# Layer-1 unit order rotated, with its query projection split into halves and rescheduled

A Trainium2 kernel in Tile, reviewed for correctness before it was run.

## The reference

~~~python
import numpy as np
import jax
import jax.numpy as jnp
def _softmax(x, axis=-1):
    return jax.nn.softmax(x, axis=axis)
def _gelu(x):
    return jax.nn.gelu(x, approximate=True)
def _silu(x):
    return jax.nn.silu(x)
def _sigmoid(x):
    return jax.nn.sigmoid(x)
def _layernorm(x, axis=-1, eps=1e-05):
    m = jnp.mean(x, axis=axis, keepdims=True)
    v = jnp.var(x, axis=axis, keepdims=True)
    return (x - m) / jnp.sqrt(v + eps)
def _scatter_add(tgt, idx, src, axis=0):
    return tgt.at[idx].add(src)
def _segment_sum(src, seg, n):
    return jax.ops.segment_sum(src, seg, n)
kernel_name = 'mk_xattn_seq_d2_seqx_r4_f7166e'
def setup_inputs(seed: int=0):
    np.random.seed(seed)
    _w = jnp.asarray
    def _rec_inputs():
        import jax
        import jax.numpy as jnp
        _rk = jax.random.key(seed)
        x = -0.0001108 + 0.9999 * jax.random.normal(jax.random.fold_in(_rk, 1), (64, 256, 320), jnp.float32)
        _lenS = 256 - jax.random.randint(jax.random.fold_in(_rk, 7), (64,), 0, max(1, 256 // 4) + 1, jnp.int32)
        _lenS2 = 77 - jax.random.randint(jax.random.fold_in(_rk, 8), (64,), 0, max(1, 77 // 4) + 1, jnp.int32)
        _ctx_2048P = jax.random.normal(jax.random.fold_in(_rk, 11), (64, 16, 512), jnp.float32)
        _ctx_2048c = jax.random.dirichlet(jax.random.fold_in(_rk, 511), 0.3 * jnp.ones((16,), jnp.float32), (64, 77))
        _ctx_2048t = jnp.einsum('bsk,bkd->bsd', _ctx_2048c, _ctx_2048P)
        _ctx_2048t = _ctx_2048t * jax.lax.rsqrt(jnp.mean(jnp.square(_ctx_2048t)) + 1e-12) * 0.953939
        ctx_2048 = -0.000395056 + 1.00006 * (_ctx_2048t + 0.3 * jax.random.normal(jax.random.fold_in(_rk, 611), (64, 77, 512), jnp.float32))
        fside_S_0 = jax.random.uniform(jax.random.fold_in(_rk, 12), (256,), jnp.float32, 0.0, 0.999706)
        return (x, ctx_2048, fside_S_0)
    x, ctx_2048, fside_S_0 = _rec_inputs()
    def _L0_xattn_setup():
        import jax, jax.numpy as jnp
        import numpy as np
        NUM_HEADS = 20
        TEXT_LEN = 77
        IP_SCALE = 1.0
        def _attend(q, k, v, sm_scale):
            scores = jnp.einsum('bhsd,bhld->bhsl', q, k) * sm_scale
            probs = jax.nn.softmax(scores, axis=-1)
            return jnp.einsum('bhsl,bhld->bhsd', probs, v)
        def _split_heads(x, h):
            b, s, c = x.shape
            return x.reshape(b, s, h, c // h).transpose(0, 2, 1, 3)
        def _merge_heads(x):
            b, h, s, d = x.shape
            return x.transpose(0, 2, 1, 3).reshape(b, s, h * d)
        key = jax.random.key(seed)
        ks = jax.random.split(key, 8)
        B, S, C, CC, L = (8, 1024, 320, 512, TEXT_LEN + 4)
        sd_q = 1.0 / np.sqrt(C)
        sd_kv = 1.0 / np.sqrt(CC)
        return {'hidden_states': jax.random.normal(ks[0], (B, S, C), jnp.float32), 'encoder_hidden_states': jax.random.normal(ks[1], (B, L, CC), jnp.float32), 'Wq': jax.random.normal(ks[2], (C, C), jnp.float32) * sd_q, 'Wk': jax.random.normal(ks[3], (C, CC), jnp.float32) * sd_kv, 'Wv': jax.random.normal(ks[4], (C, CC), jnp.float32) * sd_kv, 'Wk_ip': jax.random.normal(ks[5], (C, CC), jnp.float32) * sd_kv, 'Wv_ip': jax.random.normal(ks[6], (C, CC), jnp.float32) * sd_kv, 'Wo': jax.random.normal(ks[7], (C, C), jnp.float32) * sd_q, 'bo': jnp.zeros((C,), jnp.float32)}
    _L0_xattn_all = _L0_xattn_setup()
    _L0_xattn_in = {k: v for k, v in _L0_xattn_all.items() if k in ('Wq', 'Wk', 'Wv', 'Wk_ip', 'Wv_ip', 'Wo', 'bo')}
    del _L0_xattn_all
    def _L1_xattn_setup():
        import jax, jax.numpy as jnp
        import numpy as np
        HEADS = 20
        NUM_TOKENS = 4
        IP_SCALE = 1.0
        SEM_SCALE = 0.5
        RESCALE = 1.0
        EPS = 1e-12
        def _l2norm(x, axis=-1):
            n = jnp.sqrt(jnp.sum(x * x, axis=axis, keepdims=True))
            return x / jnp.maximum(n, EPS)
        key = jax.random.key(seed)
        ks = jax.random.split(key, 10)
        B, S, C = (2, 256, 320)
        T, E = (81, 512)
        inp = {'hidden_states': jax.random.normal(ks[0], (B, S, C), jnp.float32), 'encoder_hidden_states': jax.random.normal(ks[1], (B, T, E), jnp.float32), 'spatial_mask': jax.random.uniform(ks[2], (S,), jnp.float32), 'W_q': jax.random.normal(ks[3], (C, C), jnp.float32) * C ** (-0.5), 'W_k': jax.random.normal(ks[4], (E, C), jnp.float32) * E ** (-0.5), 'W_v': jax.random.normal(ks[5], (E, C), jnp.float32) * E ** (-0.5), 'W_k_ip': jax.random.normal(ks[6], (E, C), jnp.float32) * E ** (-0.5), 'W_v_ip': jax.random.normal(ks[7], (E, C), jnp.float32) * E ** (-0.5), 'W_out': jax.random.normal(ks[8], (C, C), jnp.float32) * C ** (-0.5), 'b_out': jnp.zeros((C,), jnp.float32)}
        return inp
    _L1_xattn_all = _L1_xattn_setup()
    _L1_xattn_in = {k: v for k, v in _L1_xattn_all.items() if k in ('W_q', 'W_k', 'W_v', 'W_k_ip', 'W_v_ip', 'W_out', 'b_out')}
    del _L1_xattn_all
    return {'x': x, 'ctx_2048': ctx_2048, 'fside_S_0': fside_S_0, 'L0_xattn_Wq': _L0_xattn_in['Wq'], 'L0_xattn_Wk': _L0_xattn_in['Wk'], 'L0_xattn_Wv': _L0_xattn_in['Wv'], 'L0_xattn_Wk_ip': _L0_xattn_in['Wk_ip'], 'L0_xattn_Wv_ip': _L0_xattn_in['Wv_ip'], 'L0_xattn_Wo': _L0_xattn_in['Wo'], 'L0_xattn_bo': _L0_xattn_in['bo'], 'L1_xattn_W_q': _L1_xattn_in['W_q'], 'L1_xattn_W_k': _L1_xattn_in['W_k'], 'L1_xattn_W_v': _L1_xattn_in['W_v'], 'L1_xattn_W_k_ip': _L1_xattn_in['W_k_ip'], 'L1_xattn_W_v_ip': _L1_xattn_in['W_v_ip'], 'L1_xattn_W_out': _L1_xattn_in['W_out'], 'L1_xattn_b_out': _L1_xattn_in['b_out']}
def reference(x, ctx_2048, fside_S_0, L0_xattn_Wq, L0_xattn_Wk, L0_xattn_Wv, L0_xattn_Wk_ip, L0_xattn_Wv_ip, L0_xattn_Wo, L0_xattn_bo, L1_xattn_W_q, L1_xattn_W_k, L1_xattn_W_v, L1_xattn_W_k_ip, L1_xattn_W_v_ip, L1_xattn_W_out, L1_xattn_b_out):
    import jax
    import jax.numpy as jnp
    def _L0_xattn_ref(hidden_states, encoder_hidden_states, Wq, Wk, Wv, Wk_ip, Wv_ip, Wo, bo):
        import jax, jax.numpy as jnp
        import numpy as np
        NUM_HEADS = 20
        TEXT_LEN = 77
        IP_SCALE = 1.0
        def _attend(q, k, v, sm_scale):
            scores = jnp.einsum('bhsd,bhld->bhsl', q, k) * sm_scale
            probs = jax.nn.softmax(scores, axis=-1)
            return jnp.einsum('bhsl,bhld->bhsd', probs, v)
        def _split_heads(x, h):
            b, s, c = x.shape
            return x.reshape(b, s, h, c // h).transpose(0, 2, 1, 3)
        def _merge_heads(x):
            b, h, s, d = x.shape
            return x.transpose(0, 2, 1, 3).reshape(b, s, h * d)
        residual = hidden_states
        B, S, C = hidden_states.shape
        H = NUM_HEADS
        D = C // H
        sm_scale = 1.0 / jnp.sqrt(jnp.asarray(D, hidden_states.dtype))
        text = encoder_hidden_states[:, :TEXT_LEN, :]
        ip = encoder_hidden_states[:, TEXT_LEN:, :]
        q = _split_heads(hidden_states @ Wq.T, H)
        k = _split_heads(text @ Wk.T, H)
        v = _split_heads(text @ Wv.T, H)
        out_text = _merge_heads(_attend(q, k, v, sm_scale))
        k_ip = _split_heads(ip @ Wk_ip.T, H)
        v_ip = _split_heads(ip @ Wv_ip.T, H)
        out_ip = _merge_heads(_attend(q, k_ip, v_ip, sm_scale))
        out = out_text + IP_SCALE * out_ip
        out = out @ Wo.T + bo
        return out + residual
    def _L1_xattn_ref(hidden_states, encoder_hidden_states, spatial_mask, W_q, W_k, W_v, W_k_ip, W_v_ip, W_out, b_out):
        import jax, jax.numpy as jnp
        import numpy as np
        HEADS = 20
        NUM_TOKENS = 4
        IP_SCALE = 1.0
        SEM_SCALE = 0.5
        RESCALE = 1.0
        EPS = 1e-12
        def _l2norm(x, axis=-1):
            n = jnp.sqrt(jnp.sum(x * x, axis=axis, keepdims=True))
            return x / jnp.maximum(n, EPS)
        B, S, C = hidden_states.shape
        H = HEADS
        Dh = C // H
        attn_scale = Dh ** (-0.5)
        residual = hidden_states
        text_ehs = encoder_hidden_states[:, :-NUM_TOKENS]
        ip_ehs = encoder_hidden_states[:, -NUM_TOKENS:]
        def heads(x):
            return x.reshape(B, -1, H, Dh).transpose(0, 2, 1, 3)
        q = heads(hidden_states @ W_q)
        k_t = heads(text_ehs @ W_k)
        v_t = heads(text_ehs @ W_v)
        scores_t = jnp.einsum('bhsd,bhtd->bhst', q, k_t) * attn_scale
        probs_t = jax.nn.softmax(scores_t, axis=-1)
        text_out = jnp.einsum('bhst,bhtd->bhsd', probs_t, v_t)
        text_out = text_out.transpose(0, 2, 1, 3).reshape(B, S, C)
        k_ip = heads(ip_ehs @ W_k_ip)
        v_ip = heads(ip_ehs @ W_v_ip)
        attn_scores = jnp.einsum('bhsd,bhnd->bhsn', q, k_ip) * attn_scale
        qsem = jnp.einsum('bhst,bte->bhse', probs_t, text_ehs)
        qsem = _l2norm(qsem)
        ip_n = _l2norm(ip_ehs)
        sem = jnp.einsum('bhse,bne->bhsn', qsem, ip_n)
        sem = jax.lax.stop_gradient(sem)
        fused = attn_scores + SEM_SCALE * sem
        probs_ip = jax.nn.softmax(fused, axis=-1)
        probs_ip = probs_ip * spatial_mask[None, None, :, None]
        ip_out = jnp.einsum('bhsn,bhnd->bhsd', probs_ip, v_ip)
        ip_out = ip_out.transpose(0, 2, 1, 3).reshape(B, S, C)
        out = text_out + IP_SCALE * ip_out
        out = out @ W_out + b_out
        out = out + residual
        return out / RESCALE
    x = _L0_xattn_ref(x, ctx_2048, L0_xattn_Wq, L0_xattn_Wk, L0_xattn_Wv, L0_xattn_Wk_ip, L0_xattn_Wv_ip, L0_xattn_Wo, L0_xattn_bo)
    x = _L1_xattn_ref(x, ctx_2048, fside_S_0, L1_xattn_W_q, L1_xattn_W_k, L1_xattn_W_v, L1_xattn_W_k_ip, L1_xattn_W_v_ip, L1_xattn_W_out, L1_xattn_b_out)
    return x
_drawn_inputs = setup_inputs
def setup_inputs(seed=0):
    import zlib
    import numpy as np
    out = dict(_drawn_inputs(seed))
    spreads = {'L0_xattn_bo': (0.0, 0.1), 'L1_xattn_b_out': (0.0, 0.1)}
    factors = {}
    for name, (base, spread) in spreads.items():
        noise = np.random.default_rng([zlib.crc32(name.encode()), seed]).standard_normal(out[name].shape)
        drawn = base * np.exp(spread * noise) if base else spread * noise
        out[name] = jnp.asarray(drawn.astype(out[name].dtype))
    for name, factor in factors.items():
        out[name] = (out[name] * factor).astype(out[name].dtype)
    return out
~~~

## The kernel before

This version passed the check below.

Parts that the change does not touch are left out, as marked.

~~~python
from contextlib import ExitStack
import concourse.bass as bass
import concourse.tile as tile
from concourse import mybir
from concourse.masks import make_identity
from concourse._compat import with_exitstack
F32 = mybir.dt.float32
AF = mybir.ActivationFunctionType
ALU = mybir.AluOpType
AX = mybir.AxisListType
PSUM = bass.MemoryType.PSUM
H = 20
D = 16
C = 320
E = 512
S = 256
T = 77
NIP = 4
TT = T - NIP
P = 128
KE = E // P
PAD = 32
CP = H * PAD
HALF = 64
GV = T + D + 1
M = 64
GR = GV - M
R0, R1 = T - M, TT - M
QR = 32
SLOTS = H + 4
UNITS = ((0, 0), (0, 1), (1, 0), (1, 1), (2, 0))
PLACES = (0, 24, 8, 32, 16)
HT = H - 4
NU = 2 * len(UNITS)
LAG = NU + 3
SCALE = D**-0.5
SEM = 0.5
EPS = 1e-12
def keep_order(tc, first):
    before = {}
    kept = {mybir.EngineType.PE, mybir.EngineType.Activation, mybir.EngineType.DVE, mybir.EngineType.Pool}
    for n, ins in enumerate(list(tc.nc.cur_bb.bb.instructions)):
        if ins.engine not in kept and not (ins.engine == mybir.EngineType.SP and n < first):
            continue
        if ins.engine in before:
            tc.add_manual_dep(
# ... lines 47 to 52 left out
def tile_two_cross_attentions(ctx: ExitStack, tc: tile.TileContext, a: dict, out: bass.AP):
    nc = tc.nc
    x_in, c_in, cip_in = a["x"], a["ctx"], a["ctx_ip"]
    NB = x_in.shape[1] // S
    NP = NB // 2
    S2 = 2 * S
    const = ctx.enter_context(tc.tile_pool(name="const", bufs=1))
    big = ctx.enter_context(tc.tile_pool(name="big", bufs=2))
    sp = ctx.enter_context(tc.tile_pool(name="sp", bufs=2))
    small = ctx.enter_context(tc.tile_pool(name="small", bufs=4))
    psc = ctx.enter_context(tc.tile_pool(name="psc", bufs=1, space=PSUM))
    dram = ctx.enter_context(tc.tile_pool(name="dram", bufs=1, space=bass.MemoryType.DRAM))
    ptr = ctx.enter_context(tc.tile_pool(name="ptr", bufs=2, space=PSUM))
    pms = ctx.enter_context(tc.tile_pool(name="pms", bufs=2, space=PSUM))
    def load_chan(name, queue):
        w = const.tile([P, 4, C], F32, tag=name, name=name)
        nc.vector.memset(w[HALF:, 2, :], 0.0)
        nc.vector.memset(w[:HALF, 3, :], 0.0)
        queue.dma_start(w[:, :2, :], a[name][: 2 * P, :].rearrange("(i p) c -> p i c", p=P))
        for b in range(2):
            queue.dma_start(w[b * HALF : (b + 1) * HALF, 2 + b, :], a[name][2 * P :, :])
        return w
    def load_out(name, queue):
        w = const.tile([P, 4, C], F32, tag=name, name=name)
        nc.vector.memset(w[HALF:, 2, :], 0.0)
        nc.vector.memset(w[:HALF, 3, :], 0.0)
        rows = a[name].rearrange("(h d) c -> h d c", d=PAD)[:, :D, :]
        for i in range(2):
            queue.dma_start(w[:, i, :], rows[8 * i : 8 * i + 8])
        for b in range(2):
            queue.dma_start(w[b * HALF : (b + 1) * HALF, 2 + b, :], rows[HT:])
        return w
    def load_ctx_weight(name, queue, into=None):
        w = const.tile([P, KE, C], F32, tag=name, name=name) if into is None else into
        queue.dma_start(w, a[name].rearrange("(k p) c -> p k c", p=P))
        return w
    def load_bias(name, queue):
        w = const.tile([P, 3], F32, tag=name, name=name)
        queue.dma_start(w[:, :2], a[name][: 2 * P, :].rearrange("(i p) o -> p (i o)", p=P))
        for b in range(2):
            queue.dma_start(w[b * HALF : (b + 1) * HALF, 2:], a[name][2 * P :, :])
        return w
    cts, xts = {}, {}
    def load_context(p):
        ct = cts[p] = big.tile([P, KE, 2, T], F32, tag="ct", name=f"ct{p}", bufs=3)
# ... lines 98 to 101 left out
    def channels(tag, name, bufs):
        t = big.tile([P, 2 * S2 + S], F32, tag=tag, name=name, bufs=bufs)
# ... lines 104 to 112 left out
    def load_rows(i):
        r0 = i * P
        n = min(P, NB * T - r0)
        cf = cfs[i] = sp.tile([P, KE, P], F32, tag="cf", name=f"cf{i}")
# ... lines 117 to 119 left out
    wk = [const.tile([P, KE, 2 * P], F32, tag=f"wk{l}", name=f"wk{l}") for l in range(2)]
    wk_last = const.tile([P, KE, P], F32, tag="wk_last", name="wk_last")
# ... lines 122 to 132 left out
    wkip = big.tile([P, KE, C], F32, tag="x", name="wkip", bufs=4)
    wvip = big.tile([P, KE, C], F32, tag="x", name="wvip", bufs=4)
    cip = big.tile([P, 2 * S2 + S], F32, tag="aT1", name="cip", bufs=1)
    cip = cip[:, : KE * NIP * NB].rearrange("p (k t) -> p k t", k=KE)
    smask = const.tile([P, 2], F32, tag="smask", name="smask")
# ... lines 138 to 151 left out
    ident = const.tile([P, P], F32, tag="ident", name="ident")
    make_identity(nc, ident)
    ones = const.tile([P, P], F32, tag="ones", name="ones")
    nc.vector.memset(ones, 1.0)
    def blocks(name, rows, n, width):
        m = const.tile([P, n], F32, tag=name, name=name)
# ... lines 158 to 173 left out
    rest1 = const.tile([P, 4, 2], F32, tag="rest1", name="rest1")
# ... lines 175 to 183 left out
    gv = [const.tile([P, 3, 4, GV], F32, tag=f"gv{b}", name=f"gv{b}") for b in range(2)]
    gr = [const.tile([P, 3, 2, GR], F32, tag=f"gr{b}", name=f"gr{b}") for b in range(2)]
# ... lines 186 to 191 left out
    v_rest = [const.tile([P, C], F32, tag=f"v_rest{b}", name=f"v_rest{b}") for b in range(2)]
    g_rest = [const.tile([P, R0], F32, tag=f"g_rest{b}", name=f"g_rest{b}") for b in range(2)]
    for t in (*v_rest, *g_rest):
        nc.vector.memset(t, 0.0)
    parts1 = [const.tile([P, 5, 2, M], F32, tag=f"parts1{i}", name=f"parts1{i}") for i in range(3)]
    for t in parts1:
        nc.vector.memset(t[:, 4], 0.0)
    vip_rows = dram.tile([NIP * NB, C], F32, tag="vip_rows", name="vip_rows")
    v_rows = {}
    kipT = const.tile([P, 3, NIP * NB], F32, tag="kipT", name="kipT")
    rip = const.tile([P, NIP * NB], F32, tag="rip", name="rip")
    def image_keys(i):
        ps = pms.tile([P, 512], F32, tag="ms", name=f"kip_ps{i}")
# ... lines 205 to 211 left out
    def image_rows():
        for r0 in range(0, NIP * NB, P):
            n = min(P, NIP * NB - r0)
            ps = pms.tile([P, 512], F32, tag="ms", name=f"vip_ps{r0}")
# ... lines 216 to 219 left out
            rows = small.tile([P, C], F32, tag="vm", name=f"vip_rows{r0}", bufs=1)
            nc.scalar.copy(rows[:n], ps[:n, :C])
            nc.sync.dma_start(vip_rows[r0 : r0 + n, :], rows[:n])
    def image_norms():
        sq = wkip.rearrange("p k c -> p (k c)")[:, : KE * NIP * NB].rearrange("p (k t) -> p k t", k=KE)
        nc.vector.tensor_mul(sq, cip, cip)
        ps = pms.tile([P, 512], F32, tag="ms", name="ss_ps")
# ... lines 227 to 232 left out
    def keys(l, p, i):
        nt = (T, TT)[l]
        if i == 0:
            kTs[l] = big.tile([P, 2, 2, T], F32, tag=f"kT{l}", name=f"kT{l}_{p}", bufs=1)
        ps = pms.tile([P, 512], F32, tag="ms", name=f"k_ps{l}_{p}_{i}")
# ... lines 238 to 243 left out
    def last_keys(p):
        ps = pms.tile([P, 512], F32, tag="ms", name=f"kl_ps{p}")
# ... lines 246 to 248 left out
        for l in range(2):
            nt = (T, TT)[l]
            kl = kls[l, p] = big.tile([P, 2, T], F32, tag=f"kl{l}", name=f"kl{l}_{p}", bufs=1 + l)
# ... lines 252 to 259 left out
    def keys_by_head(l, p, b):
        kbd = kbds[l, b] = big.tile([P, 3, 2, T], F32, tag=f"kbd{l}", name=f"kbd{l}_{p}_{b}")
# ... lines 262 to 268 left out
    def value_rows(i, l):
        n = min(P, NB * T - i * P)
        if l == 0:
            stage[i] = sp.tile([P, 2, C], F32, tag="vs", name=f"vs{i}", bufs=1)
        ps = pms.tile([P, 512], F32, tag="ms", name=f"v_ps{l}_{i}")
# ... lines 274 to 276 left out
        if l:
            v_rows[i] = dram.tile([P, 2, C], F32, tag="v_rows", name=f"v_rows{i}", bufs=8)
            nc.sync.dma_start(v_rows[i][:n], stage[i][:n])
            if (i + 2) * P < NB * T:
                load_rows(i + 2)
    def from_rows(to, l, p, b, t0, t1):
        r0 = (2 * p + b) * T
        at, end = r0 + t0, r0 + t1
# ... lines 285 to 292 left out
    def values(l, p, b):
        nt = (T, TT)[l]
        rem = nt - M
        vm = small.tile([P, C], F32, tag="vm", name=f"vm{l}_{p}_{b}", bufs=1)
        vr = v_rest[b] if l else small.tile([8 * rem, C], F32, tag="vr", name=f"vr{p}_{b}", bufs=1)
# ... lines 298 to 303 left out
    def place_values(l, p, b):
# ... lines 305 to 335 left out
        v0, vr0 = v0s[b] = (
            small.tile([P, H // 2, 2, D], F32, tag="v0", name=f"v0_{p}_{b}", bufs=2),
            small.tile([8 * rem, SLOTS, D], F32, tag="vr0", name=f"vr0_{p}_{b}", bufs=2),
# ... lines 339 to 355 left out
    def image_values(p, b):
        n, r0 = HT * NIP, (2 * p + b) * NIP
        vip = vips[p, b] = big.tile([n, 2 * P], F32, tag="vip", name=f"vip{p}_{b}", bufs=3)
# ... lines 359 to 364 left out
    def last_image_values(p, b):
        r0 = (2 * p + b) * NIP
        v = vips[p, b, "last"] = small.tile([P, NIP, HALF], F32, tag="vlast", name=f"vlast{p}_{b}", bufs=1)
        nc.sync.dma_start(v, vip_rows[r0 : r0 + NIP, 2 * P :].unsqueeze(0).broadcast_to([P, NIP, HALF]))
    grams = {}
    def gram(p, b):
        ct = cts[p]
        ps = pms.tile([P, 512], F32, tag="ms", name=f"g_ps{p}_{b}")
        for k in range(KE):
            nc.tensor.matmul(ps[:TT, :T], ct[:, k, b, :TT], ct[:, k, b, :], start=(k == 0), stop=(k == KE - 1))
        r = rip[:TT, (2 * p + b) * NIP : (2 * p + b + 1) * NIP]
        g = small.tile([P, T], F32, tag="gram", name=f"gram{p}_{b}", bufs=2)
        rows = small.tile([TT, R0], F32, tag="gram_rest", name=f"gram_rest{p}_{b}", bufs=2)
        nc.scalar.copy(g[:M, :M], ps[:M, :M])
        nc.scalar.copy(rows, ps[:TT, M:T])
        nc.gpsimd.tensor_mul(rows[:, R1:], rows[:, R1:], r)
        nc.gpsimd.tensor_scalar_mul(g[:M, M:TT], rows[:M, :R1], 2.0)
# ... lines 382 to 398 left out
    def halves(name, w, src):
        main, last = src
        ps = [pms.tile([P, 2, S], F32, tag="ms", name=f"{name}_{b}") for b in range(2)]
        for b in range(2):
            for k in range(2):
                for m in range(2):
                    nc.tensor.matmul(
                        ps[b][:, m, :], w[:, k, m * P : (m + 1) * P], main[:, k, b * S : (b + 1) * S],
                        start=(k == 0 and m == 0), stop=False,
                    )
        def rest():
            for m in range(2):
                for b in range(2):
                    rows = slice(b * HALF, (b + 1) * HALF)
                    nc.tensor.matmul(
                        ps[b][:, m, :], w[rows, 2 + b, m * P : (m + 1) * P], last[rows, :],
                        start=False, stop=(m == 1),
                    )
            return ps
        return rest
    held = {}
    def queries(l, p, m):
        main, last = xts[p]
        ps = pms.tile([P, 512], F32, tag="ms", name=f"q_ps{l}_{p}_{m}")
        if m < 2:
            q = qs[l, p, m] = big.tile([P, S2], F32, tag=f"q{l}{m}", name=f"q{l}_{p}_{m}", bufs=1)
            c = slice(m * P, (m + 1) * P)
            for i in range(2):
                nc.tensor.matmul(ps, wq[l][:, i, c], main[:, i, :], start=(i == 0), stop=False)
            for b in range(2):
                nc.tensor.matmul(ps[:, b * S : (b + 1) * S], wq[l][:, 2 + b, c], last, start=False, stop=(b == 1))
            nc.scalar.copy(q, ps)
            return
        to = [ps[s * HALF : (s + 1) * HALF, :S].rearrange("p (b t) -> p b t", b=2) for s in range(2)]
        for i in range(2):
            for s in range(2):
                nc.tensor.matmul(
                    to[s], wq[l][:, i, C - HALF :],
                    main[:, i, :].rearrange("p (b s t) -> p b s t", b=2, s=2)[:, :, s, :],
                    start=(i == 0), stop=False,
                )
        for b in range(2):
            for s in range(2):
                nc.tensor.matmul(
                    to[s][:, b, :], wq[l][:, 2 + b, C - HALF :], last[:, s * P : (s + 1) * P],
                    start=False, stop=(b == 1),
                )
        q = qs[l, p, 2] = big.tile([P, 2, P], F32, tag=f"q{l}2", name=f"q{l}_{p}_2", bufs=1)
        nc.scalar.copy(q.rearrange("p b t -> p (b t)"), ps[:, :S])
    def first_queries(p):
        rest = halves(f"q_ps0_{p}", wq[0], xts[p])
        def end():
            ps = rest()
            q = big.tile([P, 2, S2], F32, tag="q0", name=f"q0_{p}")
            for m in range(2):
                qs[0, p, m] = q[:, m, :]
            return [lambda b=b: nc.scalar.copy(q[:, :, b * S : (b + 1) * S], ps[b]) for b in range(2)]
        held["q"] = end
    def project(l, p):
        rest = halves(f"o_ps{l}_{p}", wo[l], aTs[l, p])
        def end():
            ps = rest()
            def out_of(m):
                to = xts[p][0][:, m, :]
                for b in range(2):
                    t = to[:, b * S : (b + 1) * S]
                    nc.vector.scalar_tensor_tensor(t, ps[b][:, m, :], bo[l][:, m : m + 1], t, ALU.add, ALU.add)
                if l:
                    nc.sync.dma_start(out[m * P : (m + 1) * P, p * S2 : (p + 1) * S2], to)
            return [lambda m=m: out_of(m) for m in range(2)]
        held["o"] = end
    def project_last(l, p):
        (main, last), to = aTs[l, p], xts[p][1]
        ps = pms.tile([P, 512], F32, tag="ms", name=f"o_ps{l}_{p}_2")[:, :S]
        c0, t0 = 2 * P, p * S2
        for k in range(3):
            for b in range(2):
                nc.tensor.matmul(
                    ps[b * HALF : (b + 1) * HALF, :], wo[l][:, k + b * (k == 2), c0:],
                    main[:, k, b * S : (b + 1) * S] if k < 2 else last, start=(k == 0), stop=(k == 2),
                )
        nc.vector.scalar_tensor_tensor(to, ps, bo[l][:, 2:], to, ALU.add, ALU.add)
        if l:
            for b in range(2):
                nc.sync.dma_start(out[c0:, t0 + b * S : t0 + (b + 1) * S], to[b * HALF : (b + 1) * HALF, :])
    stats = {}
    ws, pts = {}, {}
    def eight(t, u):
        return t[:, PLACES[u] : PLACES[u] + 8].rearrange("p (r e) ... -> p r e ...", e=2)
    SEM0 = 4 * T
    def scores(ps, start, stop, l, p, b, u):
        part, s = UNITS[u]
        q, kbd, t0 = qs[l, p, part], kbds[l, b], b * S + s * P
        for r in range(4):
            rows = slice(r * QR, (r + 1) * QR)
            nc.tensor.matmul(
                ps[:, r, 2 * T * l : 2 * T * (l + 1)], q[rows, b, :] if part == 2 else q[rows, t0 : t0 + P],
                kbd[rows, part].rearrange("p e t -> p (e t)"), start=start, stop=stop,
            )
    def shifted(ps, l, p, b, u):
        nt = (T, TT)[l]
        name = f"{l}_{p}_{b}{u}"
        if l and u == 0:
            stats[p, b] = (
                small.tile([P, 2 * H, NIP], F32, tag="att", name=f"att{p}_{b}", bufs=3),
                big.tile([P, 2 * H, NIP + D + 1], F32, tag="sums", name=f"sums{p}_{b}", bufs=3),
                small.tile([P, 2 * H], F32, tag="nrm", name=f"nrm{p}_{b}", bufs=3),
            )
        sc = ps[:, :, 2 * T * l : 2 * T * (l + 1)].rearrange("p r (e t) -> p r e t", t=T)
        mx = small.tile([P, 4, 2], F32, tag="mx", name=f"mx{name}")
        nc.vector.tensor_reduce(mx, sc[:, :, :, :nt], AX.X, ALU.max)
        w = ws[l] = sp.tile([P, 4, 2, T], F32, tag=f"w{l}", name=f"w{name}", bufs=2 - l)
# ... lines 511 to 513 left out
    def exponential(l, g, p, b, u):
        w = ws[l]
        if not l:
            nc.scalar.activation(w, w, AF.Exp, scale=SCALE)
            return
        two = ws[l] = parts1[g % 3]
        nc.scalar.activation(two[:, :4].rearrange("p (e a) j t -> p (a j) e t", e=2), w[:, :, :, :M], AF.Exp, scale=SCALE)
# ... lines 521 to 524 left out
    def rests(two):
        r = two[:, 4].rearrange("p j (a c) -> p (j a) c", c=QR)
        return r[:, :, : 2 * R1].rearrange("p r (e t) -> p r e t", e=2)
    def normalize(g):
        w = ws[0]
        sm = small.tile([P, 4, 2], F32, tag="sm", name=f"sm{g}")
        nc.vector.tensor_reduce(sm, w, AX.X, ALU.add)
        nc.vector.reciprocal(sm, sm)
        two = ws[0] = sp.tile([P, 8 * T], F32, tag="parts0", name=f"parts0_{g}")
        w, sm = (t.rearrange("p j g ... -> p (j g) ...") for t in (w, sm))
        for t0, t1 in ((0, M), (M, T)):
            nc.gpsimd.tensor_tensor(
                two[:, 8 * t0 : 8 * t1].rearrange("p (h t) -> p h t", h=8), w[:, :, t0:t1],
                sm.unsqueeze(2).broadcast_to([P, 8, t1 - t0]), ALU.mult,
            )
    def transposed(l, p, b, u, w):
        n = P if l else 8 * R0
        part, s = UNITS[u]
        flat = w.rearrange("p i j t -> p (i j t)") if l else w
        ps = ptr.tile([P, 4, P], F32, tag="tr", name=f"tr{l}_{p}_{b}{u}")
        pr = ptr.tile([P, 4, P], F32, tag="tr", name=f"rtr{l}_{p}_{b}{u}")
        for i in range(4):
            nc.tensor.transpose(ps[:, i, :], flat[:, i * P : (i + 1) * P], ident)
        nc.tensor.transpose(pr[:n, 0, :], flat[:, 4 * P : 4 * P + n], ident)
        if l:
            pts[1] = (
                sp.tile([P, 4, P], F32, tag="pt1", name=f"pt1_{p}_{b}_{u}"),
                sp.tile([n, P], F32, tag="pr1", name=f"pr1_{p}_{b}_{u}"),
            )
            nc.scalar.copy(pts[1][0], ps)
            nc.scalar.copy(pts[1][1], pr[:n, 0, :])
            return
        if part == 2:
            pt, rt = pts[0, 2, b] = (
                sp.tile([P, 2, S], F32, tag="pt2", name=f"pt2_{p}_{b}"),
                sp.tile([n, P], F32, tag="pr2", name=f"pr2_{p}_{b}"),
            )
            nc.scalar.copy(
                pt.rearrange("p l (s t) -> p s l t", s=2), ps.rearrange("p (s l) t -> p s l t", s=2)
            )
            nc.scalar.copy(rt, pr[:n, 0, :])
            return
        if s == 0:
            pts[0, part] = (
                sp.tile([P, 4, S], F32, tag="pt0", name=f"pt0_{p}_{b}_{part}"),
                sp.tile([n, S], F32, tag="pr0", name=f"pr0_{p}_{b}_{part}"),
            )
        pt, rt = pts[0, part]
        nc.scalar.copy(pt[:, :, s * P : (s + 1) * P], ps)
        nc.scalar.copy(rt[:, s * P : (s + 1) * P], pr[:n, 0, :])
    def keep_busy(n, pool=ptr, tag="tr"):
        if n:
            ps = pool.tile([P, 4, P], F32, tag=tag, name=f"busy{len(busy)}")
            busy.append(n)
            for i in range(n):
                nc.tensor.transpose(ps[:, i % 4, :], ident, ident)
    busy = []
    def semantics(ps, start, stop, p, b, u, rows):
        part, _ = UNITS[u]
        pt, rt = rows
        for i in range(4):
            for j in range(2):
                half_rows = slice(j * M, (j + 1) * M)
                at = SEM0 + i // 2 * GV
                nc.tensor.matmul(
                    ps[:, i % 2 * 2 + j, at : at + GV], pt[half_rows, i, :], gv[b][half_rows, part, i, :],
                    start=start and i < 2, stop=False,
                )
        for r in range(4):
            quarter = slice(r * QR, (r + 1) * QR)
            nc.tensor.matmul(
                ps[:, r, SEM0 : SEM0 + 2 * GV].rearrange("p (e d) -> p e d", d=GV)[:, :, M:],
                rt[quarter, :], gr[b][quarter, part], start=False, stop=stop,
            )
    def by_block(ps):
        return ps[:, :, SEM0 : SEM0 + 2 * GV].rearrange("p r (e t) -> p r e t", t=GV)
    def weighted(ps, p, b, u, w):
        sm = by_block(ps)
        prod = sp.tile([P, 4, 2, TT], F32, tag="prod", name=f"prod{p}_{b}{u}", bufs=1)
# ... lines 604 to 606 left out
        nc.vector.tensor_tensor(prod[:, :, :, M:], sm[:, :, :, M:TT], rests(w), ALU.mult)
        return prod
    def attend(p, b, part):
        if (0, p) not in aTs:
            aTs[0, p] = channels("aT0", f"aT0_{p}", 1)
        main, last = aTs[0, p]
        ps = pms.tile([P, 2, S], F32, tag="ms", name=f"pv{p}_{b}_{part}")
        both = b == 1 and part == 1
        def heads(to, b, pair, pt, start):
            nc.tensor.matmul(
                to, v0s[b][0][:, pair].rearrange("p e d -> p (e d)"), pt, start=start, stop=False
            )
        def rest(to, b, slot, rt, stop):
            nc.tensor.matmul(
                to, v0s[b][1][:, slot : slot + 2].rearrange("p e d -> p (e d)"), rt, start=False, stop=stop
            )
        rows = [slice(j * PAD, (j + 1) * PAD) for j in range(4)]
        pt, rt = pts[0, part]
        for j in range(4):
            heads(ps[rows[j], 0, :], b, 4 * part + j, pt[:, j, :], True)
        for j in range(4):
            rest(ps[rows[j], 0, :], b, 2 * (4 * part + j), rt, not both)
        if both:
            for j in range(4):
                heads(ps[rows[j], 1, :], j // 2, 8 + j % 2, pts[0, 2, j // 2][0][:, j % 2, :], False)
            for s in range(2):
                for j in range(4):
                    rest(
                        ps[rows[j], 1, s * P : (s + 1) * P], j // 2, HT + 4 * s + 2 * (j % 2),
                        pts[0, 2, j // 2][1], s == 1,
                    )
        nc.scalar.copy(main[:, part, b * S : (b + 1) * S], ps[:, 0, :])
        if both:
            nc.scalar.copy(last, ps[:, 1, :])
    lasts = {}
    def text_output(p, b):
        sums = stats[p, b][1]
        rec = small.tile([P, 2 * H], F32, tag="rec", name=f"rec{p}_{b}", bufs=2)
        nc.vector.reciprocal(rec, sums[:, :, NIP + D])
        an = big.tile([P, 2, HT, D], F32, tag="an", name=f"an{p}_{b}", bufs=1)
        if b == 0:
            lasts[p] = big.tile([P, 2, 2, H - HT, D], F32, tag="an_last", name=f"an_last{p}", bufs=1)
        by_head(an, lasts[p][:, :, b], sums[:, :, NIP : NIP + D], rec)
        return an
    def text_transposed(p, b):
        an = made["an"]
        if b == 0:
            aTs[1, p] = channels("aT1", f"aT1_{p}", 1)
        main = aTs[1, p][0]
        for s in range(2):
            ps = ptr.tile([P, 4, P], F32, tag="tr", name=f"atr{p}_{b}{s}")
            t = an[:, s].rearrange("p h d -> p (h d)")
            for i in range(2):
                nc.tensor.transpose(ps[:, i, :], t[:, i * P : (i + 1) * P], ident)
            t0 = b * S + s * P
            nc.scalar.copy(main[:, :, t0 : t0 + P], ps[:, :2])
    def last_image_outputs(p, b):
        v = vips[p, b, "last"].rearrange("p t (h d) -> p t h d", d=D)
        w, to = weights[p, b, "last"], lasts[p][:, :, b]
        part = [P, 2, H - HT, D]
        for t in range(NIP):
            prod = small.tile(part, F32, tag="ip_last", name=f"ip_last{p}_{b}{t}", bufs=1)
            nc.gpsimd.tensor_tensor(
                prod, v[:, t].unsqueeze(1).broadcast_to(part), w[:, :, :, t].unsqueeze(3).broadcast_to(part), ALU.mult
            )
            nc.gpsimd.tensor_add(to, to, prod)
    def last_transposed(p):
        ps = pms.tile([P, 512], F32, tag="ms", name=f"ltr{p}")
        for s in range(2):
            nc.tensor.transpose(
                ps[:, s * P : (s + 1) * P], lasts[p][:, s].rearrange("p b h d -> p (b h d)"), ident
            )
        nc.scalar.copy(aTs[1, p][1], ps[:, :S])
    one = const.tile([P, 1], F32, tag="one", name="one")
    def by_head(to, last, t, factor):
        n = t.shape[2]
        for out, at in ((to[:, 0], 0), (last, HT), (to[:, 1], H + 4)):
# ... lines 684 to 694 left out
    def image_least(p, b):
        total = stats[p, b][1][:, :, NIP + D]
        t = least[p, b] = small.tile([P, 2 * H], F32, tag="least", name=f"least{p}_{b}", bufs=1)
# ... lines 698 to 705 left out
    def image_scores(p, b):
        att, sums, r = stats[p, b]
        num = nums[p, b] = small.tile(full, F32, tag="num", name=f"num{p}_{b}", bufs=2)
# ... lines 709 to 711 left out
    def image_shifted(p, b):
        num = nums[p, b]
        most = small.tile([P, 2 * H], F32, tag="most", name=f"most{p}_{b}", bufs=1)
# ... lines 715 to 718 left out
    def image_weights(p, b):
        num = nums[p, b]
        m = small.tile([P, 2, H], F32, tag="imx", name=f"imx{p}_{b}", bufs=1)
# ... lines 722 to 725 left out
        to = weights[p, b] = small.tile([P, 2, HT, NIP], F32, tag="iw", name=f"iw{p}_{b}", bufs=2)
        last = weights[p, b, "last"] = small.tile(
            [P, 2, H - HT, NIP], F32, tag="iw_last", name=f"iw_last{p}_{b}", bufs=1
        )
        by_head(to, last, num, r)
    weights = {}
    def image_transposed(p):
        n = HT * NIP
        ps = ptr.tile([P, 4, P], F32, tag="tr", name=f"itr{p}")
        for b in range(2):
            w = weights[p, b].rearrange("p s h t -> p s (h t)")
            for s in range(2):
                nc.tensor.transpose(ps[:n, 2 * b + s, :], w[:, s], ident)
        wT = big.tile([n, S2], F32, tag="iwT", name=f"iwT{p}", bufs=1)
        nc.scalar.copy(wT, ps[:n].rearrange("p j t -> p (j t)"))
        return wT
    def image_attend(p):
        wT = made["wT"]
        both = [pms.tile([P, 512], F32, tag="ms", name=f"ipv{p}_{i}") for i in range(2)]
        for b in range(2):
            for i in range(2):
                rows = slice(i * QR, (i + 1) * QR)
                nc.tensor.matmul(
                    both[i][:, b * S : (b + 1) * S], vips[p, b][rows, i * P : (i + 1) * P],
                    wT[rows, b * S : (b + 1) * S], start=True, stop=True,
                )
        def out_of(i):
            main = aTs[1, p][0]
            if p == NP - 1:
                nc.vector.tensor_add(main[:, i, :], both[i], main[:, i, :])
                return
            nc.scalar.copy(t[:, i, :], both[i])
            if i:
                nc.gpsimd.tensor_add(main, t, main)
        t = big.tile([P, 2, S2], F32, tag="ip_out", name=f"ip_out{p}", bufs=1)
        return [lambda i=i: out_of(i) for i in range(2)]
    made = {}
    def fillers(k, p):
        f = ([], [], [], [])
        def add(half, q, fn, *args):
            if 0 <= q < NP:
                f[half].append((fn, args))
        if k == 0:
# ... lines 769 to 777 left out
            add(2, p - 1, values, 1, p - 1, 0)
        elif k == 1:
            if p == 0:
                for l in range(2):
                    add(l, p, value_rows, 1, l)
                add(1, p, place_values, 0, p, 0)
            add(0, p, queries, 0, p, 2)
            add(1, p - 1, project, 0, p - 1)
            add(1, p - 2, last_image_values, p - 2, 0)
            add(1, p - 1, place_gram, 0)
            add(1, p, keys_by_head, 0, p, 1)
            add(1, p - 1, keys_by_head, 1, p - 1, 0)
        elif k == 2:
            if p == 0:
                for i in range(2):
                    add(0, p, keys, 1, p, i)
            add(0, p - 1, project_last, 0, p - 1)
            add(1, p + 1, load_x, p + 1)
            add(1, p - 1, queries, 1, p - 1, 0)
            add(1, p - 1, place_values, 1, p - 1, 0)
            add(1, p, values, 0, p, 1)
        elif k == 3:
            add(0, p + 1, load_context, p + 1)
            add(0, p - 1, queries, 1, p - 1, 2)
            if p == 0:
                add(1, p, image_keys, 0)
            add(1, p - 1, queries, 1, p - 1, 1)
            add(1, p, place_values, 0, p, 1)
            add(1, p - 1, keys_by_head, 1, p - 1, 1)
        elif k == 4:
            if p == 0:
                add(0, p, image_keys, 1)
            else:
                add(0, p, keys, 1, p, 0)
            add(1, p - 1, values, 1, p - 1, 1)
            add(1, p - 2, last_image_outputs, p - 2, 0)
            add(1, p + 1, first_queries, p + 1)
        elif k == 5:
            if p == 0:
                add(0, p, image_keys, 2)
            add(0, p + 1, keys, 0, p + 1, 0)
            add(1, p - 1, gram, p - 1, 1)
            add(2, p - 2, text_transposed, p - 2, 1)
            add(1, p - 2, last_image_values, p - 2, 1)
        elif k == 6:
            while len(made_rows) * P < min(NB, 2 * (p + 2)) * T:
                rows_todo.extend((len(made_rows), l) for l in range(2))
                made_rows.append(rows_todo[-1])
            for n in range(len(rows_todo) // 2):
                add(0, p, value_rows, *rows_todo.pop(0))
            if p == 0:
                add(0, p, image_norms)
            else:
                add(1, p, keys, 1, p, 1)
            add(1, p, place_image_keys, p)
        elif k == 7:
            add(0, p + 1, keys, 0, p + 1, 1)
            add(1, p + 1, last_keys, p + 1)
            add(1, p - 2, lambda: made.update(wT=image_transposed(p - 2)))
            add(1, p - 2, last_image_outputs, p - 2, 1)
            add(1, p - 1, image_values, p - 1, 0)
            if p == 0:
                add(1, p, image_rows)
        elif k == 8:
# ... lines 842 to 847 left out
            add(1, p - 2, last_transposed, p - 2)
            add(3, p - 2, lambda: held.update(i=lambda: image_attend(p - 2)))
        else:
            add(0, p - 2, project, 1, p - 2)
            add(1, p + 1, values, 0, p + 1, 0)
            for b in range(2):
                add(1, p - 1, place_image_values, p - 1, b)
        return f
    rows_todo, made_rows = [], [0, 1]
    def unit(g):
        return (g // NU, g % NU // len(UNITS), g % len(UNITS)) if 0 <= g < NP * NU else None
    for i in range(2):
        keys(0, 0, i)
    last_keys(0)
    keys_by_head(0, 0, 0)
    first_queries(0)
    for fn in held.pop("q")():
        fn()
    def sums_out(ps):
        nc.scalar.copy(eight(stats[before1[:2]][1], before1[2]), by_block(ps)[:, :, :, TT:])
        if ends:
            image_least(*before1[:2])
    last0 = last1 = before1 = None
    later, early, middle = {}, {}, {}
    for g in range(NP * NU + LAG + 12):
        p, k = divmod(g, NU)
        first, second, third, begin = fillers(k, p)
        if g == NU + 3:
            in_order = len(nc.cur_bb.bb.instructions)
        load_more(g)
        now = [unit(g), unit(g - LAG)]
        ps = prod = None
        for fn, args in early.pop(g, ()):
            fn(*args)
        drains = [fn for what in ("q", "o") if what in held for fn in held.pop(what)()]
        if now[0] or now[1] or before1:
            ps = psc.tile([P, 4, 512], F32, tag="sc", name=f"sc{g}")
            todo = []
            if before1:
                todo.append((semantics, (*before1[:3], before1[4])))
            for l in range(2):
                if now[l]:
                    todo.append((scores, (l, *now[l])))
            for n, (fn, args) in enumerate(todo):
                fn(ps, n == 0, n == len(todo) - 1, *args)
        for fn, args in begin:
            fn(*args)
        if "i" in held:
            drains += held.pop("i")()
        for fn in drains:
            fn()
        ends = before1 and before1[2] == len(UNITS) - 1
        for l in range(2):
            if now[l]:
                shifted(ps, l, *now[l])
        if g in middle:
            fn, args = middle.pop(g)
            fn(*args)
        new1 = None
        if last1:
            transposed(1, *last1)
            new1 = (*last1, pts[1])
        if now[0] and k != 5:
            exponential(0, g, *now[0])
        if before1:
            prod = weighted(ps, *before1[:4])
        if g - NP * NU in (18, 19):
            keep_busy(6)
        for fn, args in first:
            fn(*args)
        if before1 and k == 8:
            sums_out(ps)
        if last0:
            transposed(0, *last0)
        idle = g - NP * NU
        if idle > 2:
            keep_busy(14 if now[1] else {13: 12, 14: 16, 15: 14, 16: 16, 17: 16}.get(idle, 0))
        if idle == 17:
            fn, args = second.pop(0)
            fn(*args)
            keep_busy(8)
        if now[0] and k == 5:
            exponential(0, g, *now[0])
        if before1 and k != 8:
            sums_out(ps)
        if now[1]:
            exponential(1, g, *now[1])
        if now[0]:
            normalize(g)
        for fn, args in later.pop(g, ()):
            fn(*args)
        if before1:
            q, b, u = before1[:3]
            nc.vector.tensor_reduce(eight(stats[q, b][2], u), prod, AX.X, ALU.add)
            if ends:
                image_squares(q, b)
                made["an"] = text_output(q, b)
                later[g + 1] = [(image_scores, (q, b))]
                middle[g + 2] = (image_shifted, (q, b))
                later[g + 2] = [(image_exponential, (q, b))]
                early[g + 3] = [(image_weights, (q, b))]
        for fn, args in second:
            fn(*args)
        if last0:
            q, b, u, _ = last0
            if u == 1 or u == len(UNITS) - 1:
                attend(q, b, int(u > 1))
        for fn, args in third:
            fn(*args)
        if g in (6, 7, 9, 10, 18, 19) or -6 <= idle <= -2:
            keep_busy(8, pms, "ms")
        if ends:
            image_norm(*before1[:2])
        last0 = (*now[0], ws[0]) if now[0] else None
        before1 = new1
        last1 = (*now[1], ws[1]) if now[1] else None
    keep_order(tc, in_order)
def kernel(**inputs):
# ... lines 966 to 972 left out
    def padded(w):
        rows = np.zeros((H, PAD, C), w.dtype)
        rows[:, :D] = w.reshape(H, D, C)
        return rows.reshape(CP, C)
    laid = {
        "x": given["x"].reshape(nb * S, C).T,
# ... lines 979 to 993 left out
    }
    nc = bacc.Bacc("TRN2", target_bir_lowering=False, num_devices=1)
    arrays, aps = {}, {}
    for name, v in laid.items():
        v = np.ascontiguousarray(v)
        arrays[f"in_{name}_dram"] = v
        aps[name] = nc.dram_tensor(
            f"in_{name}_dram", v.shape, mybir.dt.from_np(v.dtype), kind="ExternalInput"
        ).ap()
    out = nc.dram_tensor("out_0_dram", (C, nb * S), F32, kind="ExternalOutput").ap()
# ... lines 1004 to 1006 left out
    got = r.results[0]["out_0_dram"]
    return np.ascontiguousarray(got.T).reshape(nb, S, C)
~~~

## The change

The change gives each layer its own unit order. Layer 1 now starts with the last-heads unit, which needs only the small `last_queries` projection. The two full query blocks of layer 1 use the same split projection as layer 0: the main matmuls go out in one step, and the remainder and PSUM copies follow in the next. `project`, `last_queries`, `sums_out` and the first `attend` move to spread the PE and ScalarE load and to keep the two `ms` banks free.

~~~diff
--- before.py
+++ after.py
@@ -27,12 +27,13 @@
 GR = GV - M
 R0, R1 = T - M, TT - M
 QR = 32
 SLOTS = H + 4
-UNITS = ((0, 0), (0, 1), (1, 0), (1, 1), (2, 0))
-PLACES = (0, 24, 8, 32, 16)
+UNITS = (((0, 0), (0, 1), (1, 0), (1, 1), (2, 0)), ((2, 0), (0, 0), (0, 1), (1, 0), (1, 1)))
+BU = len(UNITS[0])
+PLACES = (16, 0, 24, 8, 32)
 HT = H - 4
-NU = 2 * len(UNITS)
+NU = 2 * BU
 LAG = NU + 3
 SCALE = D**-0.5
 SEM = 0.5
 EPS = 1e-12
@@ -416,43 +417,36 @@
                     )
             return ps
         return rest
     held = {}
-    def queries(l, p, m):
+    def last_queries(l, p):
         main, last = xts[p]
-        ps = pms.tile([P, 512], F32, tag="ms", name=f"q_ps{l}_{p}_{m}")
-        if m < 2:
-            q = qs[l, p, m] = big.tile([P, S2], F32, tag=f"q{l}{m}", name=f"q{l}_{p}_{m}", bufs=1)
-            c = slice(m * P, (m + 1) * P)
-            for i in range(2):
-                nc.tensor.matmul(ps, wq[l][:, i, c], main[:, i, :], start=(i == 0), stop=False)
-            for b in range(2):
-                nc.tensor.matmul(ps[:, b * S : (b + 1) * S], wq[l][:, 2 + b, c], last, start=False, stop=(b == 1))
-            nc.scalar.copy(q, ps)
-            return
+        ps = pms.tile([P, 512], F32, tag="ms", name=f"q_ps{l}_{p}_2")
         to = [ps[s * HALF : (s + 1) * HALF, :S].rearrange("p (b t) -> p b t", b=2) for s in range(2)]
         for i in range(2):
             for s in range(2):
                 nc.tensor.matmul(
                     to[s], wq[l][:, i, C - HALF :],
                     main[:, i, :].rearrange("p (b s t) -> p b s t", b=2, s=2)[:, :, s, :],
                     start=(i == 0), stop=False,
                 )
-        for b in range(2):
-            for s in range(2):
-                nc.tensor.matmul(
-                    to[s][:, b, :], wq[l][:, 2 + b, C - HALF :], last[:, s * P : (s + 1) * P],
-                    start=False, stop=(b == 1),
-                )
-        q = qs[l, p, 2] = big.tile([P, 2, P], F32, tag=f"q{l}2", name=f"q{l}_{p}_2", bufs=1)
-        nc.scalar.copy(q.rearrange("p b t -> p (b t)"), ps[:, :S])
-    def first_queries(p):
-        rest = halves(f"q_ps0_{p}", wq[0], xts[p])
+        def rest():
+            for b in range(2):
+                for s in range(2):
+                    nc.tensor.matmul(
+                        to[s][:, b, :], wq[l][:, 2 + b, C - HALF :], last[:, s * P : (s + 1) * P],
+                        start=False, stop=(b == 1),
+                    )
+            q = qs[l, p, 2] = big.tile([P, 2, P], F32, tag=f"q{l}2", name=f"q{l}_{p}_2", bufs=1)
+            nc.scalar.copy(q.rearrange("p b t -> p (b t)"), ps[:, :S])
+        return rest
+    def queries(l, p):
+        rest = halves(f"q_ps{l}_{p}", wq[l], xts[p])
         def end():
             ps = rest()
-            q = big.tile([P, 2, S2], F32, tag="q0", name=f"q0_{p}")
+            q = big.tile([P, 2, S2], F32, tag=f"q{l}", name=f"q{l}_{p}", bufs=2 - l)
             for m in range(2):
-                qs[0, p, m] = q[:, m, :]
+                qs[l, p, m] = q[:, m, :]
             return [lambda b=b: nc.scalar.copy(q[:, :, b * S : (b + 1) * S], ps[b]) for b in range(2)]
         held["q"] = end
     def project(l, p):
         rest = halves(f"o_ps{l}_{p}", wo[l], aTs[l, p])
@@ -486,9 +480,9 @@
     def eight(t, u):
         return t[:, PLACES[u] : PLACES[u] + 8].rearrange("p (r e) ... -> p r e ...", e=2)
     SEM0 = 4 * T
     def scores(ps, start, stop, l, p, b, u):
-        part, s = UNITS[u]
+        part, s = UNITS[l][u]
         q, kbd, t0 = qs[l, p, part], kbds[l, b], b * S + s * P
         for r in range(4):
             rows = slice(r * QR, (r + 1) * QR)
             nc.tensor.matmul(
@@ -538,9 +532,9 @@
                 sm.unsqueeze(2).broadcast_to([P, 8, t1 - t0]), ALU.mult,
             )
     def transposed(l, p, b, u, w):
         n = P if l else 8 * R0
-        part, s = UNITS[u]
+        part, s = UNITS[l][u]
         flat = w.rearrange("p i j t -> p (i j t)") if l else w
         ps = ptr.tile([P, 4, P], F32, tag="tr", name=f"tr{l}_{p}_{b}{u}")
         pr = ptr.tile([P, 4, P], F32, tag="tr", name=f"rtr{l}_{p}_{b}{u}")
         for i in range(4):
@@ -579,9 +573,9 @@
             for i in range(n):
                 nc.tensor.transpose(ps[:, i % 4, :], ident, ident)
     busy = []
     def semantics(ps, start, stop, p, b, u, rows):
-        part, _ = UNITS[u]
+        part, _ = UNITS[1][u]
         pt, rt = rows
         for i in range(4):
             for j in range(2):
                 half_rows = slice(j * M, (j + 1) * M)
@@ -609,9 +603,10 @@
     def attend(p, b, part):
         if (0, p) not in aTs:
             aTs[0, p] = channels("aT0", f"aT0_{p}", 1)
         main, last = aTs[0, p]
-        ps = pms.tile([P, 2, S], F32, tag="ms", name=f"pv{p}_{b}_{part}")
+        pool, tag = (pms, "ms") if b or part else (ptr, "tr")
+        ps = pool.tile([P, 2, S], F32, tag=tag, name=f"pv{p}_{b}_{part}")
         both = b == 1 and part == 1
         def heads(to, b, pair, pt, start):
             nc.tensor.matmul(
                 to, v0s[b][0][:, pair].rearrange("p e d -> p (e d)"), pt, start=start, stop=False
@@ -780,10 +775,9 @@
             if p == 0:
                 for l in range(2):
                     add(l, p, value_rows, 1, l)
                 add(1, p, place_values, 0, p, 0)
-            add(0, p, queries, 0, p, 2)
-            add(1, p - 1, project, 0, p - 1)
+            add(0, p - 1, project, 0, p - 1)
             add(1, p - 2, last_image_values, p - 2, 0)
             add(1, p - 1, place_gram, 0)
             add(1, p, keys_by_head, 0, p, 1)
             add(1, p - 1, keys_by_head, 1, p - 1, 0)
@@ -792,17 +786,18 @@
                 for i in range(2):
                     add(0, p, keys, 1, p, i)
             add(0, p - 1, project_last, 0, p - 1)
             add(1, p + 1, load_x, p + 1)
-            add(1, p - 1, queries, 1, p - 1, 0)
+            add(1, p - 1, lambda: made.update(q=last_queries(1, p - 1)))
+            add(2, p - 1, lambda: made["q"]())
             add(1, p - 1, place_values, 1, p - 1, 0)
             add(1, p, values, 0, p, 1)
         elif k == 3:
             add(0, p + 1, load_context, p + 1)
-            add(0, p - 1, queries, 1, p - 1, 2)
+            add(0, p, lambda: last_queries(0, p)())
             if p == 0:
                 add(1, p, image_keys, 0)
-            add(1, p - 1, queries, 1, p - 1, 1)
+            add(1, p - 1, queries, 1, p - 1)
             add(1, p, place_values, 0, p, 1)
             add(1, p - 1, keys_by_head, 1, p - 1, 1)
         elif k == 4:
             if p == 0:
@@ -810,9 +805,9 @@
             else:
                 add(0, p, keys, 1, p, 0)
             add(1, p - 1, values, 1, p - 1, 1)
             add(1, p - 2, last_image_outputs, p - 2, 0)
-            add(1, p + 1, first_queries, p + 1)
+            add(1, p + 1, queries, 0, p + 1)
         elif k == 5:
             if p == 0:
                 add(0, p, image_keys, 2)
             add(0, p + 1, keys, 0, p + 1, 0)
@@ -854,14 +849,14 @@
                 add(1, p - 1, place_image_values, p - 1, b)
         return f
     rows_todo, made_rows = [], [0, 1]
     def unit(g):
-        return (g // NU, g % NU // len(UNITS), g % len(UNITS)) if 0 <= g < NP * NU else None
+        return (g // NU, g % NU // BU, g % BU) if 0 <= g < NP * NU else None
     for i in range(2):
         keys(0, 0, i)
     last_keys(0)
     keys_by_head(0, 0, 0)
-    first_queries(0)
+    queries(0, 0)
     for fn in held.pop("q")():
         fn()
     def sums_out(ps):
         nc.scalar.copy(eight(stats[before1[:2]][1], before1[2]), by_block(ps)[:, :, :, TT:])
@@ -895,9 +890,9 @@
         if "i" in held:
             drains += held.pop("i")()
         for fn in drains:
             fn()
-        ends = before1 and before1[2] == len(UNITS) - 1
+        ends = before1 and before1[2] == BU - 1
         for l in range(2):
             if now[l]:
                 shifted(ps, l, *now[l])
         if g in middle:
@@ -914,9 +909,9 @@
         if g - NP * NU in (18, 19):
             keep_busy(6)
         for fn, args in first:
             fn(*args)
-        if before1 and k == 8:
+        if before1 and k in (1, 8):
             sums_out(ps)
         if last0:
             transposed(0, *last0)
         idle = g - NP * NU
@@ -927,9 +922,9 @@
             fn(*args)
             keep_busy(8)
         if now[0] and k == 5:
             exponential(0, g, *now[0])
-        if before1 and k != 8:
+        if before1 and k not in (1, 8):
             sums_out(ps)
         if now[1]:
             exponential(1, g, *now[1])
         if now[0]:
@@ -949,9 +944,9 @@
         for fn, args in second:
             fn(*args)
         if last0:
             q, b, u, _ = last0
-            if u == 1 or u == len(UNITS) - 1:
+            if u == 1 or u == BU - 1:
                 attend(q, b, int(u > 1))
         for fn, args in third:
             fn(*args)
         if g in (6, 7, 9, 10, 18, 19) or -6 <= idle <= -2:
~~~

## The check

The check is the build for the chip, then a run in the instruction-level simulator with its race detector on. The run must end, and the outputs must be finite and agree with the reference within bounds. The ways it can end:

A. it passes
B. a data race: two accesses to the same memory (SBUF, PSUM or DRAM) that nothing orders, a PSUM bank conflict among them
C. a semaphore race: a wait that different increments can meet, or an increment or clear that is not ordered with a wait and can change what the wait sees
D. deadlock or hang: instructions wait on each other for ever, whether the build finds the cycle, the simulator stops, or the run times out
E. NaN or inf turns up in an output or on the way
F. wrong values: finite, but they differ from the reference by more than the check allows
G. a read of memory that was never written or still holds another tile's data, or an access out of bounds
H. the build refuses the kernel: no space, an operand or instruction that the hardware rules do not allow, or a check of the builder such as low-precision accumulation
I. the chip stops the program with an error

## The review, before the run

**Riskiest: layer-1 query tile `q1` against its first reader.** The schedule settles this one.

- `LAG = NU + 3 = 13` is unchanged. At step `g = 10p + k`, layer 1 runs `unit(10p + k - 13)`.
- At k=3 this is pair p-1, b=0, u=0. At k=4 it is u=1.
- `UNITS[1][0]` is part 2. Its tile comes from `last_queries(1, p - 1)`, started in the second list of k=2 and closed by `made["q"]()` in the third. It is written before k=3 reads it, so it is safe.
- `UNITS[1][1]` is `(0, 0)`, so `scores` at k=4 reads `qs[1, p-1, 0]`.
- That tile comes from `add(1, p - 1, queries, 1, p - 1)` at k=3. This call only issues the main matmuls and stores `held["q"] = end`.
- At the top of k=4, `drains = [... held.pop(what)()]` calls `end`. That issues the remainder matmuls, creates `q`, fills `qs`, and returns two `nc.scalar.copy` lambdas without running them.
- The loop then emits `fn(ps, n == 0, n == len(todo) - 1, *args)`, which includes the layer-1 `scores`. Only afterwards does it run `for fn in drains: fn()`.

The first case is g=14: pair 0, b=0, u=1, `t0 = 0`. Four matmuls read `q[rows, 0:128]` of `q1_0`, and the copy that fills those columns comes later in the code. Dependencies follow code order, so the copy is ordered after the read (write-after-read) and nothing makes the read wait for data. `keep_order` fixes that same PE order.

The old code wrote part 0 in k=2 and read it in k=3, and wrote part 1 in k=3 and read it in k=5. Layer 0 escapes because `queries(0, p + 1)` starts at k=4, drains at k=5 and is first read at k=0 of the next pair.

On pair 0 the `q1` slot (`bufs=1`) has never been written. On later pairs it still holds the previous pair's queries. A never-written read is the natural report. NaN, or a build-time slot complaint, are other ways it could surface.

**`ms` PSUM slots (two).**
- `project(0)` now sits in the first list of k=1 and holds both banks until k=2. Between its old and new place there are only `transposed` and `keep_busy` on `ptr`, so no new conflict.
- At k=2 `last_queries` keeps one bank open across `attend`. `attend(p, 0, 0)` now takes `ptr`, with the same 2 KiB bank size. Safe.
- At k=3 `queries(1)` takes both banks after `last_queries(0, p)`. No visible `ms` allocation follows in that step. The `keep_busy(8, pms, "ms")` steps never have k=2 or k=3. Safe.

**Reuse of query tiles.**
- `q1`: the previous pair's last read is at `10p + 2` and the new write is at `10p + 4`. Safe.
- `q12`: last read at `10(p-1) + 8`, next write at `10p + 2`. Safe.
- `q02`: written at k=3, read at k=4 and k=9. Safe.

**Index layout.** `PLACES = (16, 0, 24, 8, 32)` matches the rotated order. `scores`, `transposed` and `semantics` take the part from the proper layer, and `eight` is used only for layer-1 statistics. `attend` still tests layer-0 units u=1 and u=4, whose order is unchanged.

**Weights and accumulation.** `wq[1]` has the same zero-padded layout as `wq[0]`, so `halves` is valid for it. It sets `start` only on the first matmul in each bank. As the Trainium skill's PSUM page states, that clears the written-bits of the whole bank over the touched quadrants, so the other column half then overwrites correctly.

**Moved `sums_out` at k=1.** It reads the current `ps` before `transposed(0)`. The unit involved is u=1, so `ends` is false there. Safe.

**SBUF space.** `q1` is 4 KiB per partition, equal to the two tiles it replaces.

Least trusted: `queries(1, p - 1)` at k=3, drained only after the k=4 scores.

Chances: A 4%, B 2%, C 1%, D 9%, E 16%, F 4%, G 57%, H 6%, I 1%.

Forecast: G.

## The result

The version read memory that it had not written, or went out of bounds.

~~~text
RuntimeError: Attempt to read data for sbuf tensor q1_0_1091 (id: 174) accessed memory that's uninitialized
~~~

## The repair

A later version passed the same check. Against the failing version:

~~~diff
--- before.py
+++ after.py
@@ -869,18 +869,21 @@
         first, second, third, begin = fillers(k, p)
         if g == NU + 3:
             in_order = len(nc.cur_bb.bb.instructions)
         load_more(g)
         now = [unit(g), unit(g - LAG)]
         ps = prod = None
         for fn, args in early.pop(g, ()):
             fn(*args)
         drains = [fn for what in ("q", "o") if what in held for fn in held.pop(what)()]
+        for fn in drains:
+            fn()
+        drains = []
         if now[0] or now[1] or before1:
             ps = psc.tile([P, 4, 512], F32, tag="sc", name=f"sc{g}")
             todo = []
             if before1:
                 todo.append((semantics, (*before1[:3], before1[4])))
             for l in range(2):
                 if now[l]:
                     todo.append((scores, (l, *now[l])))
             for n, (fn, args) in enumerate(todo):
~~~

## Why

**What the message names.** The tool reports an uninitialized read of "sbuf tensor q1_0_1091". The changed `queries` names its tile `name=f"q{l}_{p}"`, so `q1_0` is the layer-1 query tile of pair 0. The number 1091 is not needed here.

**How the read comes first.**
- `add(1, p - 1, queries, 1, p - 1)` stands under k=3. Its first trip is p=1, k=3, which is g=13 and handles pair 0.
- That call issues the main matmuls of `halves` and stores `held["q"] = end`. It writes nothing to SBUF.
- At g=14 (p=1, k=4), `drains = [fn for what in ("q", "o") if what in held for fn in held.pop(what)()]` calls `end`. This issues the remainder matmuls, creates the tile and fills `qs[1, 0, 0]` and `qs[1, 0, 1]`. It only returns the two `nc.scalar.copy` lambdas.
- `now[1]` is `unit(g - LAG)`, that is `unit(14 - 13)` = pair 0, b=0, u=1. `UNITS[1][1]` is `(0, 0)`, so part is 0, s is 0 and `t0` is 0.
- `fn(ps, n == 0, n == len(todo) - 1, *args)` then emits `scores`, whose four matmuls read `q[rows, t0 : t0 + P]`, columns 0 to 127 of `qs[1, 0, 0]`.
- Only after that does `for fn in drains:` run the copies. The b=0 copy would have filled columns 0 to 255.

Tile derives dependencies from code order, so the copy was tied to come after the read and nothing made the read wait for data. `qs` already held the key, so Python raised no error.

**Why the earlier version passed.** In it, layer-1 `queries` ended with `nc.scalar.copy(q, ps)` at once: part 0 in k=2 and part 1 in k=3, for reads from k=3 and k=5. Of the query projections, only layer 0's `first_queries` was deferred. For every pair after the first it is begun at k=4 and drained at k=5, and its first read is at k=0 of the next pair. Copies emitted after the scores were harmless there. The change gave the deferred form to a tile whose first reader is in the very step that drains it.

**The repair.** The added `for fn in drains:` / `fn()` before `ps = psc.tile(...)` puts both copies ahead of `scores`. The read becomes an ordinary read after write, which Tile orders. This cures the fault: the matmuls now consume the projected queries, and the tile is not merely filled to quiet the checker. The later version passed the check.

`drains = []` is needed as well. The old loop over `drains` still stands further down, and without the reset the copies and the `out_of` calls would be emitted twice. After the reset that loop serves only the "i" entries added by `drains += held.pop("i")()`.

The repair also moves the "o" drains of `project` and the layer-0 query copies. Neither has to do with this fault. Draining only "q" early would be narrower, not run.

**Not settled.** The run stopped at pair 0. Each later pair has the same order (pair p - 1 at g = 10p + 4), but no run shows what it would have read. The cost of making the k=4 scores wait for the copies is not shown. Lines 47 to 52 of `keep_order` are left out; the fault does not depend on them, since the dependency already follows code order.

## On a chip

By the code, the chip would be harmed too: nothing orders the copy before those four matmuls, so they would take whatever bytes lie in the `q1` slot (for later pairs probably the previous pair's queries, since it has `bufs=1`). That would give wrong layer-1 scores for one unit in every pair, with nothing in the code to signal it; no chip run is shown.

## The review in hindsight

The review was right on place, mechanism and letter. The deciding step was to separate what `end` does when called from what it returns: "creates `q`, fills `qs`, and returns two `nc.scalar.copy` lambdas without running them." Setting that against the position of `scores` in the loop gave g=14, pair 0, u=1 and columns 0 to 127, and the tool then named `q1_0`.

It also compared the old timing of layer 1 and of layer 0, which explains why the same drain loop had been harmless. No real flaw shows. Its statement that the slot "still holds the previous pair's queries" on later pairs is plausible from `bufs=1`, but no run reached them.

## What to carry to other kernels

When a producer is split into a start and a deferred end, write down the step that emits the actual write and the step that emits the first read. If they are the same step, compare their order inside the loop body. A helper that returns closures may not have written the tile yet, even if it has already registered the tile in a table. Tile orders accesses by code order, so a read emitted before its write is not made to wait. When a deferred path built for one caller is reused for another, check again how many steps lie between the drain and the first reader.
